# A change to a kernel

A Trainium2 kernel in raw Bass. Each change is traced through the code before it is run; then its result is given, and at the end why.

## The inputs

The reference program's inputs, by name, type and shape:

~~~text
L0_attn_y: float32 [8, 1024, 256]
L0_attn_Wq: float32 [1024, 256]
L0_attn_bq: float32 [1024]
L0_attn_Wk: float32 [1024, 256]
L0_attn_bk: float32 [1024]
L0_attn_Wv: float32 [1024, 256]
L0_attn_bv: float32 [1024]
L0_attn_Wo: float32 [256, 1024]
L0_attn_bo: float32 [256]
L0_ffn_router_w: float32 [64, 256]
L0_ffn_w_gate: float32 [64, 256, 192]
L0_ffn_w_up: float32 [64, 256, 192]
L0_ffn_w_down: float32 [64, 192, 256]
L0_ffn_ws_gate_up: float32 [256, 384]
L0_ffn_ws_down: float32 [192, 256]
~~~

## The kernel

This version passes the check below. Parts that the changes do not touch are left out, as marked.

~~~python
from contextlib import ExitStack
import concourse.bass as bass
from concourse import mybir
F32 = mybir.dt.float32
F32R = mybir.dt.float32r
BF16 = mybir.dt.bfloat16
U32 = mybir.dt.uint32
ALU = mybir.AluOpType
ACT = mybir.ActivationFunctionType
AX = mybir.AxisListType.X
P = 128
B, N, D = 8, 1024, 256
T = B * N
H, DK = 16, 64
HD = H * DK
PAIRS = H // 2
NP = B * PAIRS
E, TOPK, F, C = 64, 8, 192, 128
F2 = F - P
KD = D // P
TILES = T // P
KT = N // P
ROW = D + E
EPS = 1e-5
SCALE = float(DK) ** -0.5
HALF = 512
UNIT = 4
UNITS = TILES // UNIT
HIGH, LOW = 0, 1
DMA = 16
def alone(engine, met, *waits):
    waits = [(sem, v if isinstance(v, int) else engine.to_reg(v)) for sem, v in waits]
    engine.wait_ge(*met)
    for sem, value in waits:
        engine.wait_ge(sem, value)
def known(v, least):
    return isinstance(v, int) and v < least
def f32(ap):
    return ap.bitcast(F32)
def norm_stage(nc, ctx, io, keep):
    def sb(name, shape, dt=F32):
        return ctx.enter_context(nc.sbuf_tensor(name, shape, dt))
    def sem(name):
        return ctx.enter_context(nc.semaphore(name))
    psum, ident, masks = keep["psum"], keep["ident"], keep["masks"]
    transposed_ps = psum[:, 0:2, :]
    router_ps = psum[:, 2, 0:UNIT * E]
    gate_ps, up_ps, down_ps = psum[:, 3, :], psum[:, 4, :], psum[:, 5, :]
    x_in = sb("x_in", [P, 2, UNIT, D])
    normed = sb("normed", [P, 2, UNIT, D])
    xt32 = sb("xt32", [P, 2, KD, HALF])
    xt_high = sb("xt_high", [P, 2, KD, HALF], F32R)
    xt_low = sb("xt_low", [P, 2, KD, HALF], F32R)
    values = sb("values", [P, 2, UNIT, HD])
    wv32 = sb("wv32", [P, KD, HD])
    wv = sb("wv", [P, 2, KD, HD], F32R)
    wqk = sb("wqk", [P, 2, KD, HD], F32R)
    router = sb("router", [P, KD, E])
# ... lines 59 to 65 stand in the diff
    minus_half = sb("minus_half", [P, UNIT])
    rstd0 = sb("rstd0", [P, UNIT])
    newton = sb("newton", [P, UNIT])
    rstd = sb("rstd", [P, UNIT])
    row4 = sb("row4", [P, UNIT])
    logit = sb("logit", [P, UNIT, E])
    prob_e = sb("prob_e", [P, UNIT, E])
    prob = sb("prob", [P, UNIT, E])
    top = sb("top", [P, UNIT, TOPK])
    replaced = sb("replaced", [P, UNIT, E])
    chosen = sb("chosen", [P, UNIT, E])
    weight = sb("weight", [P, 2, UNIT, E])
# ... lines 78 to 84 stand in the diff
    weights_in = sem("weights_in")
    wv_in = sem("wv_in")
    w_high = sem("w_high")
    w_low = sem("w_low")
    w_stored = sem("w_stored")
    ws_high = sem("ws_high")
    ws_low = sem("ws_low")
    ready = sem("ready")
    zeros_set = sem("zeros_set")
    x_loaded = sem("x_loaded")
    normed_ready = sem("normed_ready")
    var_ready = sem("var_ready")
    pow_ready = sem("pow_ready")
    vec = sem("vec")
    xt_filled = sem("xt_filled")
    xt_highs = sem("xt_highs")
    xt_lows = sem("xt_lows")
    router_filled = sem("router_filled")
    logits_ready = sem("logits_ready")
    exp_ready = sem("exp_ready")
    weight_ready = sem("weight_ready")
    gu_filled = sem("gu_filled")
    act_own = sem("act_own")
    exp_g_ready = sem("exp_g_ready")
    chosen_ready = sem("chosen_ready")
    mask_kept = sem("mask_kept")
    hidden_ready = sem("hidden_ready")
    down_filled = sem("down_filled")
    shared_ready = sem("shared_ready")
    v_filled = sem("v_filled")
    v_copied = sem("v_copied")
    normed_stored = sem("normed_stored")
    xt_stored = sem("xt_stored")
    weight_stored = sem("weight_stored")
# ... lines 119 to 124 stand in the diff
    block = ctx.enter_context(nc.Block())
    @block.sync
    def _(sp):
        def load_weights(n):
            if n:
                sp.wait_ge(w_low, n)
            sp.dma_start(wv32[:], io[("wv", "wq", "wk")[n]].rearrange("(k p) e -> p k e", p=P)).then_inc(wv_in, DMA)
        def store_weights(n):
            sp.wait_ge(w_high, n + 1)
            sp.wait_ge(w_low, n + 1)
            for part in range(2):
                for k in range(KD):
                    sp.dma_start(io["wqk"][:, :, n - 1, part, k, :].rearrange("h p c -> p h c"),
                                 f32(wqk[:, part, k, :]).rearrange("p (h c) -> p h c", c=P)
                                 ).then_inc(w_stored, DMA)
        sp.dma_start(x_in[:, 0], x_v[0]).then_inc(x_loaded, DMA)
# ... lines 141 to 147 stand in the diff
        def unit(i, par, ahead):
            u = i * 2 + par
            if ahead:
                alone(sp, (x_loaded, DMA), (x_loaded, DMA * (u + 2)), (normed_ready, u + 1))
                sp.dma_start(x_in[:, par], x_v[bass.ds(u + 2, 1)].rearrange("o p t d -> (o p) t d")
                             ).then_inc(x_loaded, DMA)
            one = bass.ds(u, 1)
            def after(sem, per_unit, *wait):
                if known(u, 1):
                    sp.wait_ge(*wait)
                else:
                    alone(sp, (x_loaded, DMA), (sem, DMA * per_unit * u), wait)
            after(normed_stored, 1, normed_ready, u + 1)
            sp.dma_start(rows_v[one, :, :, 0:D].rearrange("o p t d -> (o p) t d"), normed[:, par]
                         ).then_inc(normed_stored, DMA)
            after(xt_stored, 4, xt_lows, u + 1)
            for part, tile in ((HIGH, xt_high), (LOW, xt_low)):
                for k in range(KD):
                    sp.dma_start(io["xt"][bass.ds(i, 1), :, part, k, par * HALF:(par + 1) * HALF]
                                 .rearrange("o p c -> (o p) c"), f32(tile[:, par, k, :])).then_inc(xt_stored, DMA)
            after(weight_stored, 1, weight_ready, u + 1)
            sp.dma_start(rows_v[one, :, :, D:ROW].rearrange("o p t d -> (o p) t d"), weight[:, par]
                         ).then_inc(weight_stored, DMA)
            for t in range(UNIT):
                if t == 0:
                    after(v_stored, UNIT, v_copied, (u * UNIT + t) * 2 + 2)
                else:
                    sp.wait_ge(v_copied, (u * UNIT + t) * 2 + 2)
                sp.dma_start(io["v"][bass.ds(i * PAIRS, PAIRS), :, par * UNIT + t, :].rearrange("h p c -> p h c"),
                             values[:, par, t, :].rearrange("p (h c) -> p h c", c=P)).then_inc(v_stored, DMA)
            after(shared_stored, 1, shared_ready, 2 * u + 2)
            sp.dma_start(moe_v[one].rearrange("o p t d -> (o p) t d"), shared[:, par]).then_inc(shared_stored, DMA)
        load_weights(1)
        unit(0, 0, True)
        store_weights(1)
        load_weights(2)
        sp.wait_ge(zeros_set, 1)
        sp.dma_start(io["rows"][T:T + C, :], zeros[:]).then_inc(pads_stored, DMA)
        sp.dma_start(io["moe"][T:T + C, :], zeros[:, 0:D]).then_inc(pads_stored, DMA)
        unit(0, 1, True)
        store_weights(2)
        with sp.Fori(1, UNITS // 2 - 1) as i:
            unit(i, 0, True)
            unit(i, 1, True)
        unit(UNITS // 2 - 1, 0, False)
        unit(UNITS // 2 - 1, 1, False)
        sp.wait_ge(w_stored, DMA * 8)
        sp.wait_ge(pads_stored, DMA * 2)
        sp.wait_ge(normed_stored, DMA * UNITS)
        sp.wait_ge(xt_stored, DMA * 4 * UNITS)
        sp.wait_ge(weight_stored, DMA * UNITS)
        sp.wait_ge(v_stored, DMA * UNIT * UNITS)
        sp.wait_ge(shared_stored, DMA * UNITS)
    @block.gpsimd
    def _(pool):
        nc.gpsimd.memset(zeros[:], 0.0).then_inc(zeros_set, 1)
        nc.gpsimd.memset(minus_half[:], -0.5).then_inc(ready, 1)
        nc.gpsimd.memset(ident[:], 0.0).then_inc(ready, 1)
        pool.wait_ge(ready, 2)
        nc.gpsimd.affine_select(out=ident[:], in_=ident[:], compare_op=ALU.not_equal, fill=1.0, base=0,
                                pattern=[[-1, P]], channel_multiplier=1).then_inc(ready, 1)
        def power(v):
            pool.wait_ge(var_ready, v + 1)
            nc.gpsimd.tensor_tensor(rstd0[:], var_eps[:], minus_half[:], ALU.pow).then_inc(pow_ready, 1)
        def low_part(v, par):
            pool.wait_ge(xt_highs, v + 1)
            if not known(v, 2):
                pool.wait_ge(xt_stored, DMA * 4 * (v - 1))
            nc.gpsimd.tensor_tensor(xt_low[:, par], xt32[:, par], f32(xt_high[:, par]), ALU.subtract
                                    ).then_inc(xt_lows, 1)
        def unit(i, par, more):
            u = i * 2 + par
            pool.wait_ge(chosen_ready, u + 1)
            nc.gpsimd.tensor_copy(masks[:, bass.ds(u * UNIT, UNIT), :], chosen[:]).then_inc(mask_kept, 1)
            if more:
                power(u + 1)
                low_part(u + 1, 1 - par)
        power(0)
        low_part(0, 0)
        unit(0, 0, True)
        unit(0, 1, True)
        with pool.Fori(1, UNITS // 2 - 1) as i:
            unit(i, 0, True)
            unit(i, 1, True)
        unit(UNITS // 2 - 1, 0, True)
        unit(UNITS // 2 - 1, 1, False)
    @block.scalar
    def _(act):
        def weight_high(n):
            act.wait_ge(wv_in, DMA * (n + 1))
            if n == 2:
                act.wait_ge(w_stored, DMA * 4)
            nc.scalar.copy((wv if n == 0 else wqk)[:, HIGH], wv32[:]).then_inc(w_high, 1)
        def shared_high():
            act.wait_ge(weights_in, DMA * 4)
            nc.scalar.copy(ws_gu[:, HIGH], ws_gu32[:]).then_inc(ws_high, 1)
        def copy_xt(v, par):
            act.wait_ge(xt_filled, v + 1)
            if not known(v, 2):
                act.wait_ge(xt_stored, DMA * 4 * (v - 1))
                act.wait_ge(down_filled, 2 * (v - 1))
            nc.scalar.copy(xt_high[:, par], transposed_ps)
            nc.scalar.copy(xt32[:, par], transposed_ps).then_inc(xt_highs, 1)
        def router_exp(u):
            act.wait_ge(logits_ready, u + 1)
            nc.scalar.activation(prob_e[:], logit[:], ACT.Exp).then_inc(exp_ready, 1)
        def unit(i, par, more, weights=None):
            u = i * 2 + par
            def values_out(lo, hi):
                for n in range(lo, hi):
                    act.wait_ge(v_filled, 8 * u + n + 1)
                    if n == 0 and not known(u, 2):
                        act.wait_ge(v_stored, DMA * UNIT * (u - 1))
                    nc.scalar.copy(values[:, par, n // 2, (n % 2) * HALF:(n % 2 + 1) * HALF],
                                   psum[:, 6 + n % 2, :]).then_inc(v_copied, 1)
            def one_plus_exp(c, rows):
                bank = down_ps if c else gate_ps
                act.wait_ge(gu_filled, 2 * u + c + 1)
                if not known(u, 1):
                    act.wait_ge(hidden_ready, 2 * (u - 1) + c + 1)
                nc.scalar.activation(exp_g[0:rows, c, :], bank[0:rows, :], ACT.Exp, scale=-1.0).then_inc(act_own, 1)
                act.wait_ge(act_own, 2 * u + c + 1)
                if c:
                    nc.scalar.copy(up_rest[:], bank[F2:P, :])
                nc.scalar.activation(exp_g[0:rows, c, :], exp_g[0:rows, c, :], ACT.Copy, bias=1.0
                                     ).then_inc(exp_g_ready, 1)
            one_plus_exp(0, P)
            values_out(0, 2)
            one_plus_exp(1, F2)
            values_out(2, 5)
            if more:
                copy_xt(u + 1, 1 - par)
            values_out(5, 8)
            if weights:
                weight_high(weights)
            if more:
                router_exp(u + 1)
            if not known(u, 2):
# ... lines 286 to 293 stand in the diff
        router_exp(0)
        unit(0, 0, True, 1)
        unit(0, 1, True, 2)
        with act.Fori(1, UNITS // 2 - 1) as i:
            unit(i, 0, True)
            unit(i, 1, True)
        unit(UNITS // 2 - 1, 0, True)
        unit(UNITS // 2 - 1, 1, False)
    @block.vector
    def _(dve):
        NORM_LINKS, VEC = 7, 20
        def weight_low(n):
            part = wv if n == 0 else wqk
            dve.wait_ge(w_high, n + 1)
            nc.vector.tensor_tensor(part[:, LOW], wv32[:], f32(part[:, HIGH]), ALU.subtract).then_inc(w_low, 1)
        def linked(start, count):
            def link(ins, standing=False):
                count[0] += 1
                ins.then_inc(vec, 1)
                if standing:
                    alone(dve, (x_loaded, DMA), (vec, start + count[0]))
                else:
                    dve.wait_ge(vec, start + count[0])
            return link
        def norm(v, par, link):
            first = isinstance(v, int) and v < 2
            dve.wait_ge(x_loaded, DMA * (v + 1))
            for t in range(UNIT):
                last = nc.vector.bn_stats(out=stats[:, t, :], in_=x_in[:, par, t, :])
            link(last, True)
            for t in range(UNIT):
                last = nc.vector.bn_aggr(out=meanvar[:, t, :], in_=stats[:, t, :])
            link(last)
            link(nc.vector.tensor_scalar(var_eps[:], meanvar[:, :, 1], EPS, None, ALU.add))
            nc.vector.tensor_copy(row4[:], var_eps[:]).then_inc(var_ready, 1)
            dve.wait_ge(pow_ready, v + 1)
            link(nc.vector.tensor_tensor(newton[:], rstd0[:], rstd0[:], ALU.mult))
            link(nc.vector.tensor_tensor(newton[:], newton[:], var_eps[:], ALU.mult))
            link(nc.vector.tensor_scalar(newton[:], newton[:], -0.5, 1.5, ALU.mult, ALU.add))
            link(nc.vector.tensor_tensor(rstd[:], newton[:], rstd0[:], ALU.mult))
            if not first:
                dve.wait_ge(normed_stored, DMA * (v - 1))
                dve.wait_ge(xt_filled, v - 1)
            for t in range(UNIT):
                last = nc.vector.tensor_scalar(normed[:, par, t, :], x_in[:, par, t, :], meanvar[:, t, 0:1],
                                               rstd[:, t:t + 1], ALU.subtract, ALU.mult)
            last.then_inc(normed_ready, 1)
        def unit(i, par, more):
            u = i * 2 + par
            first = isinstance(u, int) and u < 2
            count = [0]
            link = linked(u * VEC + NORM_LINKS, count)
            dve.wait_ge(router_filled, u + 1)
            scores = router_ps.rearrange("p (t e) -> p t e", e=E)
            wide = [P, UNIT, E]
            link(nc.vector.tensor_reduce(out=row4[:], in_=scores, axis=AX, op=ALU.max))
            nc.vector.tensor_tensor(logit[:], scores, row4[:].rearrange("p (t o) -> p t o", o=1).to_broadcast(wide),
                                    ALU.subtract).then_inc(logits_ready, 1)
            dve.wait_ge(exp_ready, u + 1)
            link(nc.vector.tensor_reduce(out=row4[:], in_=prob_e[:], axis=AX, op=ALU.add))
            link(nc.vector.reciprocal(row4[:], row4[:]))
            link(nc.vector.tensor_tensor(prob[:], prob_e[:],
                                         row4[:].rearrange("p (t o) -> p t o", o=1).to_broadcast(wide), ALU.mult), True)
            for t in range(UNIT):
                last = nc.vector.max(out=top[:, t, :], in_=prob[:, t, :])
            link(last, True)
            for t in range(UNIT):
                last = nc.vector.match_replace(out=replaced[:, t, :], in_to_replace=top[:, t, :],
                                               in_values=prob[:, t, :], imm_value=-1.0)
            link(last)
            if not known(u, 1):
                dve.wait_ge(mask_kept, u)
            nc.vector.tensor_tensor(chosen[:], prob[:], replaced[:], ALU.not_equal).then_inc(chosen_ready, 1)
            dve.wait_ge(chosen_ready, u + 1)
            link(nc.vector.tensor_tensor(prob[:], prob[:], chosen[:], ALU.mult))
            link(nc.vector.tensor_reduce(out=row4[:], in_=prob[:], axis=AX, op=ALU.add))
            link(nc.vector.reciprocal(row4[:], row4[:]))
            if not first:
                dve.wait_ge(weight_stored, DMA * (u - 1))
            nc.vector.tensor_tensor(weight[:, par], prob[:], row4[:].rearrange("p (t o) -> p t o", o=1)
                                    .to_broadcast(wide), ALU.mult).then_inc(weight_ready, 1)
            if more:
                norm(u + 1, 1 - par, link)
            for c, (rows, hidden, gate) in enumerate(((P, hidden0, gate_ps), (F2, hidden1, down_ps))):
                dve.wait_ge(exp_g_ready, 2 * u + c + 1)
                link(nc.vector.reciprocal(silu[0:rows, c, :], exp_g[0:rows, c, :]))
# ... lines 380 to 388 stand in the diff
        weight_low(0)
        unit(0, 0, True)
        weight_low(1)
        unit(0, 1, True)
        weight_low(2)
        with dve.Fori(1, UNITS // 2 - 1) as i:
            unit(i, 0, True)
            unit(i, 1, True)
        unit(UNITS // 2 - 1, 0, True)
        unit(UNITS // 2 - 1, 1, False)
    @block.tensor
    def _(pe):
        def transposes(u, par):
            pe.wait_ge(normed_ready, u + 1)
            if not known(u, 1):
                pe.wait_ge(xt_highs, u)
            for k in range(KD):
                for t in range(UNIT):
                    last = nc.tensor.transpose(transposed_ps[:, k, t * P:(t + 1) * P],
                                               normed[:, par, t, k * P:(k + 1) * P], ident[:])
            last.then_inc(xt_filled, 1)
        def values_in(u, par, lo, hi):
            for n in range(lo, hi):
                t, half = n // 2, n % 2
                if not (isinstance(u, int) and u == 0 and n < 2):
                    pe.wait_ge(v_copied, 8 * u + n - 1)
                terms = [(xt_high, HIGH), (xt_high, LOW), (xt_low, HIGH)]
                for j, (tile, part) in enumerate(terms):
                    for k in range(KD):
                        last = nc.tensor.matmul(psum[:, 6 + n % 2, :], tile[:, par, k, t * P:(t + 1) * P],
                                                wv[:, part, k, half * HALF:(half + 1) * HALF],
                                                start=(j == 0 and k == 0), stop=(j == 2 and k == KD - 1))
# ... lines 421 to 428 stand in the diff
                                                start=(j == 0 and k == 0), stop=(j == 2 and k == KD - 1))
            last.then_inc(gu_filled, 1)
        def route(u, par):
            pe.wait_ge(xt_highs, u + 1)
            if not known(u, 1):
                pe.wait_ge(logits_ready, u)
            for t in range(UNIT):
                for k in range(KD):
                    last = nc.tensor.matmul(router_ps[:, t * E:(t + 1) * E], xt32[:, par, k, t * P:(t + 1) * P],
                                            router[:, k, :], start=(k == 0), stop=(k == KD - 1))
            last.then_inc(router_filled, 1)
        def unit(i, par, more):
            u = i * 2 + par
            pe.wait_ge(xt_lows, u + 1)
            gate_up(u, par, 0)
            values_in(u, par, 0, 2)
            gate_up(u, par, 1)
            values_in(u, par, 2, 5)
            if more:
                transposes(u + 1, 1 - par)
            values_in(u, par, 5, 8)
# ... lines 450 to 463 stand in the diff
        transposes(0, 0)
        pe.wait_ge(weights_in, DMA * 4)
        route(0, 0)
        pe.wait_ge(ws_low, 1)
        pe.wait_ge(w_high, 1)
        pe.wait_ge(w_low, 1)
        unit(0, 0, True)
        unit(0, 1, True)
        with pe.Fori(1, UNITS // 2 - 1) as i:
            unit(i, 0, True)
            unit(i, 1, True)
        unit(UNITS // 2 - 1, 0, True)
        unit(UNITS // 2 - 1, 1, False)
def table_stage(nc, ctx, io, keep):
    def sb(name, shape, dt=F32):
        return ctx.enter_context(nc.sbuf_tensor(name, shape, dt))
    def sem(name):
        return ctx.enter_context(nc.semaphore(name))
    psum, masks = keep["psum"], keep["masks"]
    ones = sb("ones_bf", [P, P], BF16)
    upto = sb("upto", [P, P], BF16)
    slot_f = sb("slot_f", [P, 1])
    pad_row = sb("pad_row", [P, 1])
    expert_i = sb("expert_i", [P, E])
    counts = sb("counts", [P, E, TILES])
    carry = sb("carry", [P, E, TILES])
    running = sb("running", [P, E, TILES])
    before = sb("before", [P, E, TILES])
    tile_of = sb("tile_of", [P, E])
    base = sb("base", [P, E])
    rows = sb("rows_sb", [P, TILES // 2, P])
    scratch = sb("scratch_t", [P, E])
    consts = sem("t_consts")
    counted = sem("counted")
    counts_out = sem("counts_out")
    row_filled = sem("row_filled")
    rows_out = sem("rows_out")
    rows_stored = sem("rows_stored")
    tvec = sem("tvec")
    block = ctx.enter_context(nc.Block())
    @block.gpsimd
# ... lines 505 to 528 stand in the diff
                j = 4 * n + g
                last = nc.tensor.matmul(psum[:, n, g * P:(g + 1) * P], flat[:, j * P:(j + 1) * P], upto[:],
                                        start=True, stop=True)
            last.then_inc(row_filled, 1)
    @block.scalar
    def _(act):
        for n in range(8):
            act.wait_ge(counted, n + 1)
            nc.scalar.copy(counts[:, :, 8 * n:8 * n + 8].rearrange("p e j -> p j e"),
                           psum[:, n, :].rearrange("p (j e) -> p j e", e=E)).then_inc(counts_out, 1)
        for n in range(8):
            act.wait_ge(row_filled, n + 1)
            nc.scalar.copy(rows[:, 4 * n:4 * n + 4, :], psum[:, n, :].rearrange("p (g q) -> p g q", q=P)
                           ).then_inc(rows_out, 1)
    @block.sync
    def _(sp):
        load_tokens(sp, io, keep, 0, 0)
        load_tokens(sp, io, keep, 0, 1)
        load_weights_of(sp, io, keep, 0, 0)
        sp.wait_ge(rows_out, 8)
        sp.dma_start(io["counts"].rearrange("(g r) q -> r g q", r=P), rows[:]).then_inc(rows_stored, DMA)
        sp.wait_ge(rows_stored, DMA)
    @block.vector
    def _(dve):
        count = [0]
        def link(ins):
            count[0] += 1
            ins.then_inc(tvec, 1)
            dve.wait_ge(tvec, count[0])
        dve.wait_ge(consts, 8)
        dve.wait_ge(counts_out, 8)
        link(nc.vector.tensor_tensor_scan(running[:].rearrange("p e j -> p (e j)"),
                                          carry[:].rearrange("p e j -> p (e j)"),
                                          counts[:].rearrange("p e j -> p (e j)"), 0.0, ALU.mult, ALU.add))
        link(nc.vector.tensor_scalar(before[:], running[:], slot_f[:, 0:1], None, ALU.is_le))
        link(nc.vector.tensor_reduce(out=tile_of[:], in_=before[:], axis=AX, op=ALU.add))
        link(nc.vector.tensor_tensor(before[:], before[:], counts[:], ALU.mult))
        link(nc.vector.tensor_reduce(out=base[:], in_=before[:], axis=AX, op=ALU.add))
        nc.vector.tensor_scalar(keep["rank"][:], base[:], -1.0, slot_f[:, 0:1], ALU.mult, ALU.add)
        link(nc.vector.tensor_scalar(keep["valid"][:], tile_of[:], float(TILES), None, ALU.is_lt))
        link(nc.vector.tensor_scalar(base[:], tile_of[:], float(P), pad_row[:, 0:1], ALU.mult, ALU.subtract))
        link(nc.vector.tensor_tensor(base[:], base[:], keep["valid"][:], ALU.mult))
        link(nc.vector.tensor_scalar(keep["first"][:], base[:], pad_row[:, 0:1], None, ALU.add))
        link(nc.vector.tensor_scalar(scratch[:], tile_of[:], float(TILES - 1), float(E), ALU.min, ALU.mult))
        link(nc.vector.tensor_tensor(keep["count_row"][:], scratch[:], expert_i[:], ALU.add))
SLOTS = 4
GROUP = KT // 2
RING = 3
SCORES = 4 * KT
SHUFFLES = 12
QUADS = 4 * SLOTS
ITEMS = ({2: "PJ", 3: "MT", 5: "XT"}, {2: "PJ", 4: "GU"}, {2: "PJ", 3: "MT"}, {2: "PJ", 5: "DN"})
HAS_ITEM = {"PJ": 3, "XT": 1, "GU": 1, "DN": 1}
FILLERS = (((), (), ("RECIP10", "RECIP11")),
           (("RECIP12", "RECIP13"), ("OUT1",), ("TOKEN0", "TOKEN1", "TOKEN2")),
           (("SILU0", "SILU1"), ("SILU2",), ("RECIP00", "RECIP01")),
           (("RECIP02", "RECIP03"), ("OUT0",), ()))
FULL = (True, True, True, True)
HEAD = [(-2, (False, False, False, True)), (-1, (False, False, True, True)), (0, (False, True, True, True)),
        (1, FULL), (2, FULL)]
LOOP0, LOOP1 = 3, NP - 3
TAIL = [(NP - 3, FULL), (NP - 2, (True, True, True, False)), (NP - 1, (True, True, False, False)),
        (NP, (True, False, False, False))]
assert (LOOP1 - LOOP0) % 2 == 0
def run_steps(engine, step):
    for s, flags in HEAD:
        step(s, s % 2, flags)
    with engine.Fori(0, (LOOP1 - LOOP0) // 2) as i:
        for k in range(2):
            step(i * 2 + LOOP0 + k, (LOOP0 + k) % 2, FULL)
    for s, flags in TAIL:
        step(s, s % 2, flags)
def present(name, g, flags):
    fin, att, nxt, prj = flags
    if name == "MT":
        return nxt if g == 2 else att
    return flags[HAS_ITEM[name]]
def at_most(v, most):
    return min(v, most) if isinstance(v, int) else v
def ring_place(g, j):
# ... lines 609 to 612 left out
        last = max(m for m in range(SCORES + 2) if m % RING == place)
        return "score", SCORES * (s - 1) + last - 2 + 1
    before = place - RING
# ... lines 616 to 622 left out
def one(ap, i, pattern, out):
    return ap[bass.ds(i, 1)].rearrange(f"o {pattern} -> {out}", p=P)
# ... lines 625 to 628 left out
def load_tokens(sp, io, keep, p, half):
    if known(p, 1) or not known(p, FIRST_RELOAD):
        cols = slice(half * HALF, (half + 1) * HALF)
        sp.dma_start(f32(keep["x_t"][:, :, :, cols]), one(io["xt"][:, :, :, :, cols], p // PAIRS, "p a k c", "(o p) a k c")
# ... lines 633 to 638 left out
def attention_stage(nc, ctx, io, keep):
    def sb(name, shape, dt=F32):
        return ctx.enter_context(nc.sbuf_tensor(name, shape, dt))
    def sem(name):
        return ctx.enter_context(nc.semaphore(name))
# ... lines 644 to 648 left out
    q_rest = sb("q_rest", [DK + 1, 2, 2, 2, HALF], F32R)
# ... lines 650 to 655 left out
    probs = sb("probs", [P, KT, 2, HALF])
    sums = sb("sums", [P, 2, 2, HALF])
    out_raw = sb("out_raw", [P, 2, HALF])
    sum_all = sb("sum_all", [P, 2, HALF])
# ... lines 660 to 662 left out
    w_gu = sb("w_gu", [P, 2, KD, 2 * F])
    w_d0 = sb("w_d0", [P, 2, D])
    w_d1 = sb("w_d1", [P, 2, D])
# ... lines 666 to 672 left out
    up_rest = sb("up_rest_e", [F2, P])
    silu = sb("silu_e", [P, 2 * P])
    hidden = sb("hidden_e", [P, 2 * P])
    y_e = sb("y_e", [P, 2, D])
# ... lines 677 to 705 left out
    hidden_ready = sem("hidden_e_ready")
# ... lines 707 to 717 left out
    def _(pe):
# ... lines 719 to 723 left out
        def score(s, par, fin, g, i, h):
# ... lines 725 to 733 left out
            cols = slice(half * HALF, (half + 1) * HALF)
            nc.tensor.matmul(out, k_full[:, par, h, keys], q_full[:, par, h, cols], start=True, stop=False)
# ... lines 736 to 739 left out
        def quad(s, par, flags, q):
# ... lines 741 to 758 left out
            for part in range(2):
                for h in range(2):
                    rows = slice(DK * h, DK * (h + 1))
                    last = nc.tensor.matmul(work[:, 2 * h + part, :], high[rows, 1 - par, 0, q * P:(q + 1) * P],
                                            high[rows, 1 - par, 1, part * HALF:(part + 1) * HALF], start=True, stop=True)
                    if part == 1:
                        last.then_inc(quad_filled, 1)
        def pv(p, par, gg):
# ... lines 767 to 771 left out
            for i in range(GROUP):
                kt = GROUP * (gg % 2) + i
                for h in range(2):
                    rows = slice(DK * h, DK * (h + 1))
                    last = nc.tensor.matmul(out_ps[rows, :], v_sb[:, par, kt, rows], probs[:, kt, h, :],
# ... lines 777 to 786 left out
        def item(s, par, flags, g, name):
            fin, att, nxt, prj = flags
            reduced = QUADS * (s + 1) + 4 * g
            if name == "PJ":
                which, half = g % 2, g // 2
                cols = slice(half * HALF, (half + 1) * HALF)
# ... lines 793 to 802 left out
                for j, (wp, xp) in enumerate(terms):
                    for kd in range(KD):
                        last = nc.tensor.matmul(out, w_qk[:, par, which, wp, kd, :], x_t[:, xp, kd, cols],
# ... lines 806 to 826 left out
            elif name == "DN":
                pe.wait_ge(quad_reduced, at_most(reduced - 1, QUADS * NP))
                pe.wait_ge(hidden_ready, s + 1)
                nc.tensor.matmul(work[:, 1, 0:D], hidden[:, 0:P], w_d0[:, par, :], start=True, stop=False)
                nc.tensor.matmul(work[:, 1, 0:D], hidden[:, P:2 * P], w_d1[:, par, :], start=False, stop=True
# ... lines 832 to 853 left out
    def _(act):
        def item(s, par, g, name):
            if name == "PJ":
# ... lines 857 to 860 left out
                nc.scalar.activation(high[:, par, which, half * HALF:(half + 1) * HALF], work[:, 0, :],
                                     ACT.Identity, bias=bias[:, par, which:which + 1]).then_inc(highs_ready, 1)
            elif name == "XT":
                act.wait_ge(xt_filled, s + 1)
                nc.scalar.copy(x_et[:].rearrange("p k c -> p (k c)"), work[:, 1, 0:D]).then_inc(xt_copied, 1)
            elif name == "GU":
                act.wait_ge(gu_filled, s + 1)
                if not known(s, 1):
                    act.wait_ge(hidden_ready, s)
                nc.scalar.activation(silu[:], work[:, 1, P:3 * P], ACT.Exp, scale=-1.0)
                nc.scalar.copy(up_gate[:], work[:, 1, 0:3 * P])
                nc.scalar.copy(up_rest[:], work[F2:P, 1, 2 * P:3 * P]).then_inc(gate_ready, 1)
            elif name == "DN":
# ... lines 874 to 876 left out
                nc.scalar.activation(y_e[:, par, :], work[:, 1, 0:D], ACT.Copy, scale=x_e[:, par, bass.ds(s + D, 1)]
# ... lines 878 to 908 left out
    def _(dve):
        nc.vector.memset(ones[:], 1.0).then_inc(set_up, 1)
        nc.vector.memset(merged[:], 0.0).then_inc(set_up, 1)
        nc.vector.memset(hidden[:], 0.0).then_inc(set_up, 1)
# ... lines 913 to 920 left out
        def low_part(s, par, g):
            which, half = g % 2, g // 2
            cols = slice(half * HALF, (half + 1) * HALF)
            dve.wait_ge(highs_ready, 4 * (s + 2) + g + 1)
            nc.vector.scalar_tensor_tensor(
                out=low[:, par, which, cols], in0=work[:, 0, :], scalar=bias[:, par, which:which + 1],
                in1=f32(high[:, par, which, cols]), op0=ALU.add, op1=ALU.subtract).then_inc(lows_ready, 1)
# ... lines 928 to 932 left out
        def filler(s, par, flags, name):
            fin, att, nxt, prj = flags
            if name.startswith("RECIP"):
# ... lines 936 to 941 left out
                cols = slice(n * P, (n + 1) * P)
                nc.vector.reciprocal(sum_all[:, half, cols], sum_all[:, half, cols]).then_inc(recip_ready, 1)
            elif name.startswith("OUT"):
# ... lines 945 to 952 left out
                nc.vector.tensor_tensor(out_raw[:, half, :], out_ps, sum_all[:, half, :], ALU.mult
                                        ).then_inc(out_ready, 1)
            elif name.startswith("SILU") and att:
                n = int(name[-1])
                if n == 0:
                    dve.wait_ge(gate_ready, s + 1)
                    nc.vector.tensor_scalar(silu[:], silu[:], 1.0, None, ALU.add).then_inc(silu_vec, 1)
                    return
                dve.wait_ge(silu_vec, 3 * s + 1)
                cols = slice((n - 1) * P, n * P)
                nc.vector.reciprocal(silu[:, cols], silu[:, cols]).then_inc(silu_vec, 1)
            elif name.startswith("TOKEN") and nxt:
# ... lines 965 to 974 left out
                else:
                    if not known(s, 1):
                        dve.wait_ge(scattered, DMA * s)
                    nc.vector.tensor_scalar(token[:, 1 - par:2 - par], n_before[:], keep["valid"][:, bass.ds(e, 1)],
                                            keep["first"][:, bass.ds(e, 1)], ALU.mult, ALU.add
# ... lines 980 to 1003 left out
    def _(pool):
# ... lines 1005 to 1008 left out
        def step(s, par, flags):
# ... lines 1010 to 1018 left out
            for half in range(2) if att else ():
                for kt in range(1, KT):
                    if (half, kt) == (1, GROUP):
                        pool.wait_ge(silu_vec, 3 * s + 3)
                        nc.gpsimd.tensor_tensor(silu[:], up_gate[:, P:3 * P], silu[:], ALU.mult).then_inc(gated, 1)
                        pool.wait_ge(gated, s + 1)
                        nc.gpsimd.tensor_tensor(hidden[:, 0:P], up_gate[:, 0:P], silu[:, 0:P], ALU.mult)
                        nc.gpsimd.tensor_tensor(hidden[0:F2, P:2 * P], up_rest[:], silu[0:F2, P:2 * P], ALU.mult
                                                ).then_inc(hidden_ready, 1)
# ... lines 1028 to 1050 left out
        def fetch(s, par):
            alone(pool, (standing, 1), (tokens_ready, s + 2))
            nc.gpsimd.indirect_dma_start(
                out=x_e[:, 1 - par, :], out_offset=None, in_=io["rows"],
# ... lines 1055 to 1059 left out
    def _(sp):
# ... lines 1061 to 1067 left out
        def store(p, half):
# ... lines 1069 to 1072 left out
            sp.dma_start(one(io["ot"][:, :, half * HALF:(half + 1) * HALF], p, "p c", "(o p) c"), out_raw[:, half, :]
                         ).then_inc(out_stored[half], DMA)
        def step(s, par, flags):
            fin, att, nxt, prj = flags
            loads = prj and not (isinstance(s, int) and s == NP - 3)
            p, pp = s + 1, 1 - par
            if nxt:
# ... lines 1080 to 1085 left out
                for h in range(2):
                    rows = slice(DK * h, DK * (h + 1))
                    top, bottom = slice(0, DK), slice(DK, P)
                    for dst, to, src, which in ((k_full, top, high, 1), (k_full, bottom, high, 1),
                                                (q_full, top, high, 0), (q_full, bottom, low, 0),
                                                (k_rest, top, low, 1)):
                        sp.dma_start(f32(dst[to, pp, h, :]), f32(src[rows, pp, which, :])).then_inc(placed, DMA)
                    sp.dma_start(f32(q_rest[0:DK, pp, :, h, :]),
                                 f32(high[rows, pp, 0, :]).rearrange("p (n c) -> p n c", c=HALF)).then_inc(placed, DMA)
            if att:
                shift_out(s, par, 1)
            if nxt:
# ... lines 1098 to 1108 left out
                sp.dma_start(w_d1[0:F2, pp, :], io["w_down"][bass.ds(p, 1), P:F, :].rearrange("o p d -> (o p) d")
# ... lines 1110 to 1136 left out
def output_stage(nc, ctx, io, keep):
    def sb(name, shape, dt=F32):
        return ctx.enter_context(nc.sbuf_tensor(name, shape, dt))
    def sem(name):
        return ctx.enter_context(nc.semaphore(name))
    psum, ident = keep["psum"], keep["ident"]
    wo32, loaded_w = keep["wo32"], keep["loaded_w"]
    wo = sb("wo", [P, 2, PAIRS, D], F32R)
# ... lines 1145 to 1147 left out
    ot32 = sb("ot32", [P, 2, PAIRS, HALF])
    ot = sb("ot_sb", [P, 2, 2, PAIRS, HALF], F32R)
    projected = sb("projected", [P, 2, KD, HALF])
    x_in = sb("x_out", [P, 2, UNIT, D])
    moe = sb("moe_sb", [P, 2, UNIT, D])
    rest = sb("rest", [P, 2, UNIT, D])
    y = sb("y", [P, 2, UNIT, D])
# ... lines 1155 to 1182 left out
    def _(sp):
        def unit(i, par):
# ... lines 1185 to 1190 left out
            for n in range(2):
                sp.dma_start(ot32[:, par, n * BATCH:(n + 1) * BATCH],
                             io["ot"][bass.ds(i * PAIRS + n * BATCH, BATCH), :, par * HALF:(par + 1) * HALF]
# ... lines 1194 to 1251 left out
    def _(dve):
        dve.wait_ge(wo_high, 1)
        nc.vector.tensor_tensor(wo[:, LOW], wo32[:], f32(wo[:, HIGH]), ALU.subtract).then_inc(wo_low, 1)
        def add_rest(u, par):
# ... lines 1256 to 1258 left out
            for n in range(2):
                dve.wait_ge(y_filled, 2 * u + n + 1)
                nc.vector.tensor_tensor(y[:, par, 2 * n:2 * n + 2, :],
                                        psum[:, 4 + 2 * par + n, :].rearrange("p (t d) -> p t d", d=D),
# ... lines 1263 to 1286 left out
    def _(pe):
# ... lines 1288 to 1303 left out
        def turn(u, par):
# ... lines 1305 to 1307 left out
            for n in range(2):
                for t in range(2):
                    for c in range(KD):
                        tok = slice((2 * n + t) * P, (2 * n + t + 1) * P)
                        last = nc.tensor.transpose(psum[:, 4 + 2 * par + n, t * D + c * P:t * D + (c + 1) * P],
# ... lines 1313 to 1331 left out
def build(nc, io):
    def dram(name, shape):
        return nc.dram_tensor(name, shape, F32, kind="Internal").ap()
    io["rows"] = dram("rows", [T + C, ROW])
    io["moe"] = dram("moe", [T + C, D])
# ... lines 1337 to 1341 left out
    with ExitStack() as ctx:
        keep = {
            "psum": ctx.enter_context(nc.psum_tensor("psum", [P, 8, HALF], F32)),
# ... lines 1345 to 1351 left out
        keep["wo32"] = ctx.enter_context(nc.sbuf_tensor("wo32", [P, PAIRS, D], F32))
# ... lines 1353 to 1366 left out
def kernel(**inputs):
# ... lines 1368 to 1371 left out
    arrays = {
        "x": a["attn_y"].reshape(T, D),
# ... lines 1374 to 1377 left out
        "w_gu": np.concatenate([a["ffn_w_up"][:, :, 0:P], a["ffn_w_gate"][:, :, 0:P], a["ffn_w_gate"][:, :, P:F],
                                a["ffn_w_up"][:, :, P:F]], axis=2),
        "w_down": a["ffn_w_down"], "ws_gu": np.concatenate([a["ffn_ws_gate_up"][:, c] for c in (
            slice(0, P), slice(F, F + P), slice(P, F), slice(F + P, 2 * F))], axis=1), "ws_d": a["ffn_ws_down"],
    }
    nc = bacc.Bacc("TRN2", target_bir_lowering=False, num_devices=1)
    io, feed = {}, {}
# ... lines 1385 to 1387 left out
        io[name] = nc.dram_tensor(f"in_{name}", v.shape, F32, kind="ExternalInput").ap()
    io["out"] = nc.dram_tensor("out_y", (T, D), F32, kind="ExternalOutput").ap()
    build(nc, io)
    got = run_bass_kernel_spmd(nc, [feed], core_ids=[0])
    return got.results[0]["out_y"].reshape(B, N, D)
~~~

## The check

Each version is built for the chip and then run in the instruction-level simulator with its race detector on. The run must end, and the outputs must be finite and agree with the reference within bounds. A version can fail by a data race, a semaphore race, a deadlock, NaN or inf, wrong values, a read of memory that it has not written, or a refusal by the build. The simulator fills memory that was never written with NaN and refuses most reads of bytes that still belong to an earlier tile.

## Change 1, to the kernel above

~~~diff
--- before.py
+++ after.py
@@ -59,7 +59,7 @@
     ws_gu32 = sb("ws_gu32", [P, KD, 2 * F])
     ws_gu = sb("ws_gu", [P, 2, KD, 2 * F], F32R)
     ws_d0 = sb("ws_d0", [P, D])
-    ws_d1 = sb("ws_d1", [F2, D])
+    ws_d1 = sb("ws_d1", [P, D])
     stats = sb("stats", [P, UNIT, 6])
     meanvar = sb("meanvar", [P, UNIT, 2])
     var_eps = sb("var_eps", [P, UNIT])
@@ -78,7 +78,7 @@
     exp_g = sb("exp_g", [P, 2, HALF])
     silu = sb("silu", [P, 2, HALF])
     hidden0 = sb("hidden0", [P, HALF])
-    hidden1 = sb("hidden1", [F2, HALF])
+    hidden1 = sb("hidden1", [P, HALF])
     up_rest = sb("up_rest", [F2, HALF])
     shared = sb("shared", [P, 2, UNIT, D])
     zeros = sb("zeros", [P, ROW])
@@ -119,6 +119,7 @@
     v_stored = sem("v_stored")
     shared_stored = sem("shared_stored")
     pads_stored = sem("pads_stored")
+    rest_zero = sem("rest_zero")
     x_v = io["x"].rearrange("(u t p) d -> u p t d", p=P, t=UNIT)
     rows_v = io["rows"][0:T, :].rearrange("(u t p) d -> u p t d", p=P, t=UNIT)
     moe_v = io["moe"][0:T, :].rearrange("(u t p) d -> u p t d", p=P, t=UNIT)
@@ -141,7 +142,7 @@
         sp.dma_start(router[:], io["router"].rearrange("(k p) e -> p k e", p=P)).then_inc(weights_in, DMA)
         sp.dma_start(ws_gu32[:], io["ws_gu"].rearrange("(k p) e -> p k e", p=P)).then_inc(weights_in, DMA)
         sp.dma_start(ws_d0[:], io["ws_d"][0:P, :]).then_inc(weights_in, DMA)
-        sp.dma_start(ws_d1[:], io["ws_d"][P:F, :]).then_inc(weights_in, DMA)
+        sp.dma_start(ws_d1[0:F2, :], io["ws_d"][P:F, :]).then_inc(weights_in, DMA)
         load_weights(0)
         sp.wait_ge(x_loaded, DMA)
         sp.dma_start(x_in[:, 1], x_v[1]).then_inc(x_loaded, DMA)
@@ -286,8 +287,9 @@
                 act.wait_ge(shared_stored, DMA * (u - 1))
             for n in range(2):
                 act.wait_ge(down_filled, 2 * u + n + 1)
+                bank = up_ps if n else down_ps
                 nc.scalar.copy(shared[:, par, 2 * n:2 * n + 2, :],
-                               down_ps.rearrange("p (t d) -> p t d", d=D)).then_inc(shared_ready, 1)
+                               bank.rearrange("p (t d) -> p t d", d=D)).then_inc(shared_ready, 1)
         copy_xt(0, 0)
         shared_high()
         weight_high(0)
@@ -380,9 +382,11 @@
                 link(nc.vector.tensor_tensor(silu[0:rows, c, :], gate[0:rows, :], silu[0:rows, c, :], ALU.mult))
                 if not known(u, 1):
                     dve.wait_ge(down_filled, 2 * u)
-                nc.vector.tensor_tensor(hidden[:], up_rest[:] if c else up_ps, silu[0:rows, c, :], ALU.mult
+                nc.vector.tensor_tensor(hidden[0:rows, :], up_rest[:] if c else up_ps, silu[0:rows, c, :], ALU.mult
                                         ).then_inc(hidden_ready, 1)
             assert count[0] == VEC or not more, count[0]
+        nc.vector.memset(hidden1[F2:P, :], 0.0).then_inc(rest_zero, 1)
+        nc.vector.memset(ws_d1[F2:P, :], 0.0).then_inc(rest_zero, 1)
         norm(0, 0, linked(0, [0]))
         dve.wait_ge(ws_high, 1)
         nc.vector.tensor_tensor(ws_gu[:, LOW], ws_gu32[:], f32(ws_gu[:, HIGH]), ALU.subtract).then_inc(ws_low, 1)
@@ -421,8 +425,10 @@
                 last.then_inc(v_filled, 1)
         def gate_up(u, par, c):
             if not known(u, 1):
-                pe.wait_ge(*((shared_ready, 2 * u) if c else (hidden_ready, 2 * (u - 1) + 1)))
+                pe.wait_ge(*((shared_ready, 2 * u - 1) if c else (hidden_ready, 2 * (u - 1) + 1)))
             for out, col in ((down_ps, 2 * P),) if c else ((gate_ps, 0), (up_ps, P)):
+                if out is up_ps and not known(u, 1):
+                    pe.wait_ge(shared_ready, 2 * u)
                 for j, (part, tile) in enumerate(((HIGH, xt_high), (LOW, xt_high), (HIGH, xt_low))):
                     for k in range(KD):
                         last = nc.tensor.matmul(out, ws_gu[:, part, k, col:col + P], tile[:, par, k, :],
@@ -450,14 +456,15 @@
             if more:
                 route(u + 1, 1 - par)
             pe.wait_ge(hidden_ready, 2 * u + 2)
+            if known(u, 1):
+                pe.wait_ge(rest_zero, 2)
             for n in range(2):
-                if n or not (isinstance(u, int) and u == 0):
-                    pe.wait_ge(shared_ready, 2 * u + n)
+                bank = up_ps if n else down_ps
                 for t in range(2):
                     cols = slice((2 * n + t) * P, (2 * n + t + 1) * P)
-                    nc.tensor.matmul(down_ps[:, t * D:(t + 1) * D], hidden0[:, cols], ws_d0[:],
+                    nc.tensor.matmul(bank[:, t * D:(t + 1) * D], hidden0[:, cols], ws_d0[:],
                                      start=True, stop=False)
-                    last = nc.tensor.matmul(down_ps[:, t * D:(t + 1) * D], hidden1[:, cols], ws_d1[:],
+                    last = nc.tensor.matmul(bank[:, t * D:(t + 1) * D], hidden1[:, cols], ws_d1[:],
                                             start=False, stop=True)
                 last.then_inc(down_filled, 1)
         pe.wait_ge(ready, 3)
@@ -505,24 +512,26 @@
     def _(pool):
         nc.gpsimd.memset(ones[:], 1.0).then_inc(consts, 1)
         nc.gpsimd.memset(upto[:], 1.0).then_inc(consts, 1)
-        nc.gpsimd.memset(carry[:], 1.0).then_inc(consts, 1)
+        pool.wait_ge(consts, 2)
+        nc.gpsimd.affine_select(out=upto[:], in_=upto[:], compare_op=ALU.is_ge, fill=0.0, base=0,
+                                pattern=[[1, P]], channel_multiplier=-1).then_inc(consts, 1)
         nc.gpsimd.iota(slot_f[:], pattern=[[1, 1]], base=0, channel_multiplier=1,
                        allow_small_or_imprecise_dtypes=True).then_inc(consts, 1)
         nc.gpsimd.iota(pad_row[:], pattern=[[1, 1]], base=T, channel_multiplier=1,
                        allow_small_or_imprecise_dtypes=True).then_inc(consts, 1)
         nc.gpsimd.iota(expert_i[:], pattern=[[1, E]], base=0, channel_multiplier=0,
                        allow_small_or_imprecise_dtypes=True).then_inc(consts, 1)
-        pool.wait_ge(consts, 6)
-        nc.gpsimd.affine_select(out=upto[:], in_=upto[:], compare_op=ALU.is_ge, fill=0.0, base=0,
-                                pattern=[[1, P]], channel_multiplier=-1).then_inc(consts, 1)
+        nc.gpsimd.memset(carry[:], 1.0).then_inc(consts, 1)
+        pool.wait_ge(consts, 7)
         nc.gpsimd.memset(carry[:, :, 0:1], 0.0).then_inc(consts, 1)
     @block.tensor
     def _(pe):
-        pe.wait_ge(consts, 8)
+        pe.wait_ge(consts, 1)
         flat = masks[:].rearrange("p j e -> p (j e)")
         for n in range(8):
             nc.tensor.matmul(psum[:, n, :], ones[:], flat[:, n * HALF:(n + 1) * HALF], start=True, stop=True
                              ).then_inc(counted, 1)
+        pe.wait_ge(consts, 3)
         for n in range(8):
             pe.wait_ge(counts_out, n + 1)
             for g in range(4):
~~~

### Trace

1. The hunks in order.
 - `ws_d1` goes from `[F2, D]` to `[P, D]` (F2 = 64).
 - `hidden1` goes from `[F2, HALF]` to `[P, HALF]`.
 - New semaphore `rest_zero`.
 - The load of the last shared weight rows targets `ws_d1[0:F2, :]`.
 - Scalar: the shared copy reads `up_ps` (bank 4) for n = 1 and `down_ps` (bank 5) for n = 0.
 - Vector: `hidden[0:rows, :]` is written; two memsets of rows 64..127 of `hidden1` and `ws_d1` increment `rest_zero`.
 - PE `gate_up`: the c = 1 wait becomes `shared_ready` 2u−1; a `shared_ready` 2u wait stands before the `up_ps` matmuls.
 - PE down: waits `rest_zero` 2 at u = 0, drops the `shared_ready` 2u+n waits, and alternates banks 5 and 4.
 - Table stage: the Pool constants are reordered; PE waits `consts` 1 and then 3 in place of 8.

2. Space and shapes. A 64-row tensor already reserves its bytes on all 128 partitions, so the two taller tensors add nothing per partition. `hidden[0:rows, :]` has rows = 128 for `hidden0` and 64 for `hidden1`. The other operands match: `up_ps` and `silu[0:128]`, then `up_rest` and `silu[0:64]`. At c = 1 both SBUF inputs start at partition 0. All are fp32.

3. Who writes every byte of the K = 128 operands? `ws_d1` rows 0..63 come from the DMA, counted in `weights_in`; PE passes `pe.wait_ge(weights_in, DMA * 4)` before any unit. `ws_d1` rows 64..127 come from the second memset. `hidden1` rows 0..63 come from the c = 1 `tensor_tensor`, and rows 64..127 from the first memset. The DMA and the memset touch disjoint partitions, so their missing mutual order is harmless. The sum gains 0 × 0 terms only.

4. Are the memsets ordered with the first read? They increment `rest_zero` by 1 each, before `norm(0, 0, ...)`, and the PE line `pe.wait_ge(rest_zero, 2)` runs at u = 0 because `known(0, 1)` is true. Later units write only `hidden[0:rows, :]`, so rows 64..127 are never written again. In the loop u is an expression and the wait is absent, but PE has already passed it. The memsets write SBUF from partition 64 for 64 rows and have no inputs, so the two-quadrant hang of the Vector engine does not arise. They do not increment `vec`, so its counts hold.

5. Bank 4 across a unit, u = 0. `gate_up(0, 0)` fills banks 3 and 4. Vector reads `up_ps` in its c = 0 product, which raises `hidden_ready` to 1. PE then waits `hidden_ready` 2u+2 = 2 before the down matmuls. The increments come from one engine in order, so the bank 4 read has finished before the n = 1 matmuls write bank 4. Other readers of bank 4 before that: none at u = 0.

6. Bank 5, u = 0. `gate_up(0, 1)` fills it. Scalar reads rows 0..63 in the Exp and rows 64..127 in the `up_rest` copy, both ahead of the activation that raises `exp_g_ready` to 2. Vector's c = 1 gate product reads bank 5 after that and is linked on `vec` before the `hidden_ready` 2 increment. The PE wait on 2 therefore covers all three reads before n = 0 writes bank 5.

7. The dropped waits: could n = 1 at u = 0 collide with Scalar's copy of n = 0? The copy after `down_filled` 1 reads bank 5, and n = 1 writes bank 4. The Trainium skill on PSUM says different banks do not collide. The old wait for `shared_ready` 1 protected a single bank and has no object now. The copy of n = 1 waits `down_filled` 2, raised by the last bank 4 matmul.

8. Next unit, u = 1. `gate_up(1, 0)` waits `hidden_ready` 2·0+1 = 1 and writes bank 3, while Scalar may still be copying banks 5 and 4. Before bank 4, `if out is up_ps and not known(u, 1)` holds: the loop variable is the very object named `up_ps`. PE waits `shared_ready` 2, which is unit 0's n = 1 copy done. `gate_up(1, 1)` waits `shared_ready` 1, already implied, before bank 5; Vector's reads of bank 5 in unit 0 ended at `hidden_ready` 2. The down matmuls of u = 1 come later on PE, so the removed `shared_ready` 2u wait is covered too.

9. A middle trip, i = 5, par = 0, u = 10. The bank 4 wait is 20: Scalar makes two increments per unit, so units 0..9 give exactly 20. The bank 5 wait is 19, below it. The last unit is u = 15: waits 30 and 29, with 30 increments from units 0..14. At the end `shared_ready` is 32, and SP waits 2u+2 = 32. The constants agree.

10. Does moving the wait on 2u ahead of `values_in(u, par, 0, 2)` close a cycle? Scalar's copies for u−1 need `down_filled` 2u, raised at the end of PE unit u−1, and for u−1 ≥ 2 `shared_stored` 16(u−2), from SP unit u−3 and earlier. Ahead of those copies Scalar does `values_out(5, 8)` of u−1 and `router_exp(u)`. The latter needs `logits_ready` u+1 from Vector after `route(u)`, and PE issues `route(u)` inside unit u−1 before its down matmuls. Vector reaches that point after c = 1 of unit u−1, apart from the one-off `weight_low` calls. `weight_low(1)` needs `w_high` 2, from `weight_high(1)`, which precedes `router_exp` on Scalar and needs only `wv_in` and thus `w_low` 1. `weight_low(2)` needs `w_high` 3, where Scalar waits `w_stored` 64: SP's `store_weights(1)`, which follows SP unit 0 and needs `w_low` 2. SP unit 0 needs only unit 0 results and the second x load's consumers. None of these needs a PE step of unit u. No cycle.

11. Do the two down groups in one bank harm each other? t = 0 completes before t = 1 starts with `start=True`. The skill says such a start clears bits over the bank, not data, so columns 0..255 keep their sums. Nothing accumulates on them afterwards. Bank 4 behaves as bank 5 did, and the following `gate_up` opens with a start over all 512 columns.

12. Rewriting of `hidden0` and `hidden1`: Vector waits `down_filled` 2u before the products of u ≥ 1, which counts both down halves of unit u−1. PE increments once per n, so 2 per unit still holds.

13. Table stage counts. Pool now raises: `ones` 1, `upto` 2, the select 3, `slot_f` 4, `pad_row` 5, `expert_i` 6, `carry` 7, the `carry[:, :, 0:1]` memset 8. The select rewrites `upto` after `pool.wait_ge(consts, 2)`; the zero slice follows `pool.wait_ge(consts, 7)`. Vector's wait on 8 still means everything.

14. Can the PE wait on 1 be met by the `upto` memset before `ones` is complete? Each Q7 core takes Pool instructions in strict FIFO order, and an instruction completes when all eight cores have finished it. The second can complete only when every core has passed the first. So 1 means `ones`, and 3 means the select: it is held by the wait on 2, and the iotas are behind it on every core. The first eight matmuls read only `ones` and `masks`; `upto` is first read after the wait on 3. `masks` belongs to the finished earlier block, and the old wait on 8 came from Pool constants, not from the masks.

15. PE against Scalar in the table stage: the second loop still waits `counts_out` n+1 before overwriting bank n. Nothing there leaned on the dropped value.

16. Weighing. The riskiest new access is the down matmul into bank 4 and Scalar's read of it. It is closed before by `pe.wait_ge(hidden_ready, 2 * u + 2)` and after by `pe.wait_ge(shared_ready, 2 * u)` under `if out is up_ps`. Next comes the early PE wait on `consts`, closed by the FIFO of the Pool cores. The new rows are zeroed and awaited. No fault was found, and the forecast is a pass.

Verdict before the run: it passes the check (chance of passing: 93 in 100).

### Result

The version passed the check.

## Why change 1 passed

A near version failed with a data race:

~~~text
RaceCondition: Serialization hazard (Pool instruction with Q7 core 0 writing SBUF partitions 64-79 then Pool instruction with Q7 core 4 writing SBUF partitions 64-79): the earlier instruction is Pool instruction #6 and engine Pool is only synchronized with Pool instructions through #4 when the current instruction issues; two Q7 cores both reading, or both writing, the same 16 SBUF partitions at the same time can corrupt data and hang the Pool engine (seen on trn2 hardware). Make the Pool engine wait for the earlier instruction's completion before it issues the current one.
Earlier instruction:
[cut]
~~~

From that version to this one:

~~~diff
--- before.py
+++ after.py
@@ -202,6 +202,4 @@
     @block.gpsimd
     def _(pool):
-        nc.gpsimd.memset(hidden1[F2:P, :], 0.0).then_inc(rest_zero, 1)
-        nc.gpsimd.memset(ws_d1[F2:P, :], 0.0).then_inc(rest_zero, 1)
         nc.gpsimd.memset(zeros[:], 0.0).then_inc(zeros_set, 1)
         nc.gpsimd.memset(minus_half[:], -0.5).then_inc(ready, 1)
@@ -388,4 +386,6 @@
                                         ).then_inc(hidden_ready, 1)
             assert count[0] == VEC or not more, count[0]
+        nc.vector.memset(hidden1[F2:P, :], 0.0).then_inc(rest_zero, 1)
+        nc.vector.memset(ws_d1[F2:P, :], 0.0).then_inc(rest_zero, 1)
         norm(0, 0, linked(0, [0]))
         dve.wait_ge(ws_high, 1)
~~~

The easiest place to break was the engine that zeroes the new rows. The passing version does it on Vector: `nc.vector.memset(hidden1[F2:P, :], 0.0).then_inc(rest_zero, 1)` and the same for `ws_d1`.

The near version issued both memsets from Pool, right before `nc.gpsimd.memset(zeros[:], 0.0)`, with no wait between. Q7 cores count from an operand's start partition. At start 64, core 0 writes partitions 64-79; in a memset starting at 0, core 4 writes them. That is the message's pair of cores; the part of the message shown does not name the memsets, so the `ws_d1` one followed by `zeros` is likely the pair. The cores are not held together between Pool instructions, so core 4 could write beside core 0.

The deciding rule, that two cores must not both write the same 16 partitions at the same time, comes from the message, and the hazard is real on trn2. The Trainium skill on GPSIMD adds that consecutive Pool instructions are no barrier between cores. With the memsets gone, the printed Pool operands start at partition 0, so each core keeps its own partitions. `pe.wait_ge(rest_zero, 2)` still orders PE after the memsets. For the rest, banks 4 and 5 are held by `pe.wait_ge(hidden_ready, 2 * u + 2)` and the two `shared_ready` waits.

The trace in hindsight. The forecast was right. Steps 5 to 8 decided the banks, step 4 the order of the memsets and step 14 the shorter `consts` wait. The trace never asked what these memsets would do on Pool.

Step 10 is false in "the second x load's consumers": SP waits `(x_loaded, DMA * (u + 2))`, 32 at u = 0, the load itself landing, and `normed_ready` 1, unit 0's own. No cycle follows.

Step 11 is false in "t = 0 completes before t = 1 starts": the Trainium skill on TensorE has one matmul's drain overlap the next one's fill; they start and complete in program order, which suffices.

The pass settles the deadlock and race doubts for the simulator only.

To carry over. When a change adds a Pool memset of a slice that starts above partition 0 beside Pool instructions that start at 0, count the Q7 cores from each start partition and look for a wait between them, or put the memset on Vector as here.
